# A change to a kernel

A Trainium2 kernel in raw Bass. Each change is traced through the code before it is run; then its result is given, and at the end why.

## The inputs

From the reference program:

~~~python
kernel_name = 'mk_adaln_attn_ffn_d1_seqx_r8_6cc4bd'
~~~

The reference program's inputs, by name, type and shape:

~~~text
x: float32 [128, 32, 512]
itok_B_78_3631: int32 [128]
itok_B_0_7: int32 [128]
itok_B_2182_4065: int32 [128]
_lenS: int32 [128]
L0_cond_log_dt: float32 [32]
L0_cond_C: float32 [32, 64, 2]
L0_cond_log_A_real: float32 [32, 64]
L0_cond_A_imag: float32 [32, 64]
L0_cond_D: float32 [32]
L0_attn_Wq: float32 [512, 512]
L0_attn_bq: float32 [512]
L0_attn_Wk: float32 [256, 512]
L0_attn_bk: float32 [256]
L0_attn_Wv: float32 [256, 512]
L0_attn_bv: float32 [256]
L0_cond2_W_sess: float32 [8, 32, 64]
L0_cond2_b_sess: float32 [8, 64]
L0_cond2_W2: float32 [64, 32]
L0_cond2_b2: float32 [32]
L0_ffn_W_base: float32 [512, 512]
L0_ffn_b_base: float32 [512]
L0_ffn_W_router: float32 [8, 512]
L0_ffn_b_router: float32 [8]
L0_ffn_lora_A: float32 [8, 512, 16]
L0_ffn_lora_B: float32 [8, 16, 512]
~~~

## The kernel

This version passes the check below. Parts that the changes do not touch are left out, as marked.

~~~python
from contextlib import ExitStack
import numpy as np
import concourse.bass as bass
from concourse import mybir
F32 = mybir.dt.float32
F32R = mybir.dt.float32r
I32 = mybir.dt.int32
ALU = mybir.AluOpType
ACT = mybir.ActivationFunctionType
AX = mybir.AxisListType.X
B, T, C = 128, 32, 512
LB = C // 128
NG = 8
GB = B // NG
NU = GB // 4
TOK = GB * T
NMODE = 64
NSESS, HID = 8, 64
NEXP, RANK = 8, 16
KI, KK = 16, 32
PADW = 640
VW = 17
# ... lines 23 to 31 left out
def _cols(table, spec):
    at = 0
    for name, n in spec:
        table[name] = (at, at + n)
        at += n
    return at
SW = _cols(SCOL, [("logs", 64), ("aimag", 32), ("cre", 32), ("cim", 32), ("dskip", 32), ("bsess", NSESS),
                  ("turn", 3), ("angle", 3), ("lpos", LB), ("cpos", 1), ("kvec", KK), ("ivec", KI)])
PW = _cols(PCOL, [("bq", 4), ("bk", 2), ("b2", 32), ("brout", NEXP), ("bv", 256), ("bbase", C)])
CW = _cols(CCOL, [("evenodd", 2), ("own", 4), ("causal", T), ("chan", LB), ("ident", 128)])
IW = _cols(ICOL, [("length", B), ("sid_bc", 32), ("chans", 32), ("seq", B), ("sid_ph", 64)])
def wait(eng, sem, value):
    if isinstance(value, int) and value <= 0:
        return
    eng.wait_ge(sem, value)
def adaln_attn_ffn(nc, xT, xN, early, pk, cst, ints, wq, wk, wv, wsess, w2, wbase, wsmall, lorab, out, kpad, yspill, vrows):
    with ExitStack() as ctx:
        def sb(name, shape, dt=F32):
            return ctx.enter_context(nc.sbuf_tensor(name, shape, dt))
        def sem(name):
            return ctx.enter_context(nc.semaphore(name))
        P_ = sb("params", [128, PW])
        K_ = sb("consts", [128, CW])
        wq_s = [sb(f"wq_{n}", [128, LB, C], F32R) for n in ("hi", "lo")]
# ... lines 56 to 63 stand in the diff
        w2bd = sb("w2bd", [128, 64])
        bsel = sb("bsel", [128, 64])
        wbd = [sb(f"wbd_{n}", [128, NU, 256], F32R) for n in ("hi", "lo")]
        y_hi = sb("y_hi", [128, LB, TOK], F32R)
        y_lo = sb("y_lo", [128, LB, TOK], F32R)
        c2T_hi = sb("c2T_hi", [128, 2, LB, 128], F32R)
        c2T_lo = sb("c2T_lo", [128, 2, LB, 128], F32R)
        q_st = sb("q_st", [128, 4, TOK])
        k_st = sb("k_st", [128, 2, TOK])
        v_st = sb("v_st", [128, NU, 2, 8 * VW])
        kbd = sb("kbd", [128, 2, 4, TOK])
        vbd = sb("vbd", [128, 2, 4, 4, 8 * VW])
        big = sb("big", [128, 16384])
        yT = big[:, :].rearrange("p (l b h) -> p l b h", l=LB, b=B)
        yG = big[:, :].rearrange("p (l g t) -> p l g t", l=LB, g=NG)
        S = big[:, 0:2048].rearrange("p (s n) -> p s n", s=2)
        ET = big[:, 2048:4096].rearrange("p (s n) -> p s n", s=2)
        x1 = big[:, 4096:6144].rearrange("p (u n) -> p u n", u=NU)
        xg = big[:, 6144:8192].rearrange("p (u n) -> p u n", u=NU)
        c2s = big[:, 8192:9216].rearrange("p (s n) -> p s n", s=2)
        hsm = big[:, 9216:9760].rearrange("p (u n) -> p u n", u=NU)
        rt = big[:, 9760:10016].rearrange("p (m n) -> p m n", m=8)
        rinv = big[:, 10016:10048].rearrange("p (f m) -> p f m", f=2)
        rmax = big[:, 10048:10112].rearrange("p (s m) -> p s m", s=2)
        ohg = big[:, 10112:10144].rearrange("p (s u) -> p s u", s=NSESS)
        bsg = big[:, 10144:10152]
# ... lines 90 to 100 stand in the diff
        modes = kbd[:, :, :, :].rearrange("p a b c -> p (a b c)")
        ang = vbd[:, :, :, :, :].rearrange("p a b c d -> p (a b c d)")
        L_ = big[:, 0:512]
        R_ = big[:, 512:1536]
        zrow = big[0:32, 1536:1664]
        If = big[:, 1664:1664 + IW]
        wstage = big[:, 2048:8736]
        E_ = big[:, 8736:8736 + SW]
        I_ = big[:, 9216:9216 + IW].bitcast(I32)
        btmp = big[:, 9664:9728]
        chans = big[:, 9728:9760]
        toep = [modes[:, C * k:C * k + C] for k in range(4)]
        xs = [q_st[:, k, :] for k in range(4)]
        toep_s = [[t[:, k, :, :].rearrange("p c n -> p (c n)") for k in range(2)]
                  + [w[:, 2 * k:2 * k + 2, :].rearrange("p u n -> p (u n)") for k in range(2)]
                  for t, w in zip((c2T_hi, c2T_lo), wbd)]
        xs_s = (y_hi, y_lo)
        lmask = k_st[:, 0, :].rearrange("p (l b) -> p l b", l=LB)
        ps = [ctx.enter_context(nc.psum_tensor(f"ps{i}", [128, 512], F32)) for i in range(8)]
        def par(name, lo=0, hi=128):
            a, b = PCOL[name]
            return P_[lo:hi, a:b]
        def con(name, lo=0, hi=128):
            a, b = CCOL[name]
            return K_[lo:hi, a:b]
        def ear(name, lo=0, hi=128):
            a, b = SCOL[name]
            return E_[lo:hi, a:b]
# ... lines 129 to 147 stand in the diff
        stored = [sem(f"stored{u}") for u in range(NU)]
        NV, NU_ = 32 * KK, 32 * KI
        v0, u0, u1, end = 96, 96 + NV, 96 + NV + NU_, 96 + NV + 2 * NU_
        th = modes[:, 0:96]
        thV = modes[:, 96:96 + NV]
        thU = modes[:, 96 + NV:96 + NV + NU_]
        expV = modes[:, 1632:1632 + NV]
# ... lines 155 to 157 left out
        tmpa = big[:, 10240:10240 + end]
        ucr = big[:, 12800:12800 + NU_]
        uci = big[:, 13312:13312 + NU_]
# ... lines 161 to 164 left out
        def small2(n):
            return tU[:, 32 * n:32 * n + 64]
        def over_n(a, n):
            return a.rearrange("p (h o) -> p h o", o=1).broadcast_to([128, 32, n])
        def outer(eng, o, a, vec, n):
            return eng.tensor_tensor(o.rearrange("p (h n) -> p h n", h=32), over_n(a, n),
                                     ear(vec).rearrange("p (o n) -> p o n", o=1).broadcast_to([128, 32, n]), ALU.mult)
# ... lines 172 to 184 stand in the diff
        def chunk_of(j, kind, n):
            return chunks(j).index((kind, n))
        block = ctx.enter_context(nc.Block())
        @block.sync
        def _(sp):
            sp.dma_start(E_[:, :], early).then_inc(early_in, 16)
            sp.dma_start(I_[:, :], ints).then_inc(ints_in, 16)
            for w, staged, _split in weights:
                sp.dma_start(staged, w).then_inc(weights_in, 16)
            sp.dma_start(K_[:, :], cst).then_inc(params_in, 16)
            sp.dma_start(P_[:, :], pk).then_inc(params_in, 16)
            def load_x(t, k):
                if not isinstance(t, int) or t > 0:
                    sp.wait_ge(xlo_made, 4 * t + k - 3)
                    sp.wait_ge(ints_in, 16)
# ... lines 200 to 206 stand in the diff
            sp.wait_ge(conv_taken, 32)
            for g in range(2, NG):
                sp.dma_start(yspill[g], yG[:, :, g, :]).then_inc(y_spilled, 16)
            def place_k(j, waits):
                if waits:
                    wait(sp, scores_done, 8 * j)
                wait(sp, qk_taken, 6 * j + (6 if waits else 2))
                for e in range(2):
                    for r in range(4):
                        p = 64 * e + 16 * r
                        sp.dma_start(kbd[p:p + 16, :, r, :], k_st[p:p + 16, :, :]).then_inc(kbd_in, 16)
            def store_v(j):
                sp.wait_ge(v_taken, 4 * j + 4)
                sp.wait_ge(ints_in, 16)
                sp.dma_start(vrows[j].rearrange("u b k e w -> (b k) u e w"), v_st[:, :, :, :]).then_inc(v_stored, 16)
            def place_v(j, u):
                wait(sp, v_stored, 16 * j + 16)
                wait(sp, attn_done, 2 * (4 * j + u) - 2)
                sp.wait_ge(ints_in, 16)
                for ge in range(4):
                    sp.dma_start(vbd[32 * ge:32 * ge + 32, u % 2, :, ge, :],
                                 vrows[j, u, :, :, ge % 2, :].rearrange("b k w -> k b w")).then_inc(vbd_in[u % 2], 16)
            def load_y(j):
# ... lines 230 to 238 stand in the diff
            for u in range(NU):
                sp.dma_start(xg[:, u, :], xN[0, :, u, :]).then_inc(x_in, 16)
            def group(i, more_y, more):
                place_v(i, 2); place_v(i, 3)
                if more:
                    place_k(i + 1, True)
                    store_v(i + 1)
# ... lines 246 to 248 left out
                for u in range(NU):
                    sp.wait_ge(out_taken, 4 * i + u + 1)
                    sp.wait_ge(ints_in, 16)
                    sp.dma_start(out[i, :, u, :], xg[:, u, :]).then_inc(stored[u], 16)
                if more:
                    for u in range(NU):
                        sp.wait_ge(stored[u], 16 * i + 16)
                        sp.wait_ge(ints_in, 16)
                        sp.dma_start(xg[:, u, :], xN[i + 1, :, u, :]).then_inc(x_in, 16)
            group(0, True, True)
            with sp.Fori(1, 6) as i:
# ... lines 260 to 262 left out
            for u in range(NU):
                sp.wait_ge(stored[u], 16 * NG)
        @block.tensor
        def _(pe):
            pe.wait_ge(modes_ready, 1)
            for h in range(32):
                mm = pe.matmul(ps[6 + h // 16][0:KI, h % 16 * KK:(h % 16 + 1) * KK], L_[:, h * KI:(h + 1) * KI],
                               R_[:, h * KK:(h + 1) * KK], start=True, stop=True)
            mm.then_inc(kern_done, 1)
            def conv(t, k):
                pe.wait_ge(tlo_made, 4 * t + k + 1)
                pe.wait_ge(xlo_made, 4 * t + k + 1)
                if not isinstance(t, int) or t > 0:
                    pe.wait_ge(conv_taken, 4 * t + k - 3)
                for d in range(LB):
                    for m, (a, x) in enumerate(products(toep_s, xs_s)):
                        mm = pe.matmul(ps[k][:, 128 * d:512], a[k][:, 128 * d:128 * d + 128],
                                       x[:, k, 0:512 - 128 * d], start=(d == 0 and m == 0),
                                       stop=(d == LB - 1 and m == 2))
                mm.then_inc(conv_done, 1)
            for k in range(4):
                conv(0, k)
            with pe.Fori(1, 8) as t:
                for k in range(4):
                    conv(t, k)
            def project(j, c):
                kind, n = chunks(j)[c]
# ... lines 290 to 296 stand in the diff
                    else:
                        pe.wait_ge(qk_taken, 6 * j + taken_before(j, c - 1, "qk"))
                a = 128 * n
                for l in range(LB):
                    if c == 0:
                        pe.wait_ge(ylo_made, LB * j + l + 1)
                    for m, (w, y) in enumerate(products({"q": wq_s, "k": wk_s, "v": wv_s}[kind], (y_hi, y_lo))):
                        f = dict(start=(l == 0 and m == 0), stop=(l == LB - 1 and m == 2))
                        if kind == "v":
                            mm = pe.matmul(bank[:, 0:256], y[:, l, a:a + 128], w[:, l, :], **f)
                        else:
                            mm = pe.matmul(bank[:, :], w[:, l, a:a + 128], y[:, l, :], **f)
                mm.then_inc(proj_done, 1)
            def scores(i, u):
                n = 4 * i + u
                if u == 0:
                    pe.wait_ge(qbd_made, 8 * i + 8)
                    pe.wait_ge(kbd_in, 16 * 8 * (i + 1))
                    wait(pe, c2_biased, 4 * i)
                for k in range(2):
                    wait(pe, scores_taken, 2 * n + k - 1)
                    for b in (4 * u + 2 * k, 4 * u + 2 * k + 1):
                        for f in range(2):
                            at = 256 * (b % 2) + 128 * f
                            mm = pe.matmul(ps[k][:, at:at + 128], qbd[f][:, b, :, :],
                                           kbd[:, f, :, 32 * b:32 * b + 32], start=True, stop=True)
                    mm.then_inc(scores_done, 1)
            def attend(i, u):
                n = 4 * i + u
                pe.wait_ge(vbd_in[u % 2], 16 * 4 * (2 * i + u // 2 + 1))
                if u == 0:
                    wait(pe, out_taken, 4 * i)
                pe.wait_ge(transposed, n + 1)
                for f in range(2):
                    wait(pe, norm_taken, 2 * n + f - 1)
                    for b in range(4):
                        for r in range(4):
                            at = 256 * b + 128 * f + 32 * r
                            v = (4 * f + r) * VW
                            mm = pe.matmul(ps[2 + f][32 * b:32 * b + 32, 68 * r:68 * r + 68],
                                           ET[:, u % 2, at:at + 32], vbd[:, u % 2, b, :, v:v + VW],
                                           start=True, stop=True)
                    mm.then_inc(attn_done, 1)
            def cond_h(i, u):
                n = 4 * i + u
                pe.wait_ge(x1lo_made, n + 1)
                if u == 0:
                    pe.wait_ge(wbd_made, 4 * i + 4)
                for p in range(2):
                    wait(pe, gelu_done, 2 * n + p - 1)
                    for m, (w, x) in enumerate(products(wbd, (x1_hi[u], x1_lo[u]))):
                        mm = pe.matmul(ps[6 + p][:, :], w[:, u, 128 * p:128 * p + 128], x,
                                       start=(m == 0), stop=(m == 2))
                    mm.then_inc(h_done, 1)
            def cond_out(i, u):
                n = 4 * i + u
                pe.wait_ge(gelu_done, 2 * n + 2)
                if u == 0:
                    pe.wait_ge(scores_taken, 8 * i + 8)
                wait(pe, c2_biased, n - 1)
                for c in range(LB):
                    for p in range(2):
                        mm = pe.matmul(ps[u % 2][:, 128 * c + 64 * p:128 * c + 64 * p + 64],
                                       gel[:, u % 2, p, 128 * c:128 * c + 128], w2bd[:, :], start=True, stop=True)
# ... lines 361 to 375 stand in the diff
                if u == 0:
# ... lines 377 to 382 stand in the diff
                                       start=(c == 0 and m == 0), stop=False)
                mm.then_inc(base_done, 1)
            def turn_h(i):
                pe.wait_ge(hw_made, i + 1)
                pe.wait_ge(small_taken, 4 * i + 4)
                for u in range(NU):
                    mm = pe.transpose(ps[4][:, 128 * u:128 * u + 128], hw[:, u, :], con("ident"))
# ... lines 390 to 397 stand in the diff
                        project(i + 1, c)
                A(0)
                scores(i, 1); A(1); attend(i, 0); A(2)
                scores(i, 2); A(3); attend(i, 1); A(4)
                scores(i, 3); A(5); attend(i, 2); A(6); A(7); A(8); A(9)
                attend(i, 3)
                for k in range(NU + 3):
# ... lines 405 to 412 left out
                base(i, 2); base(i, 3)
                turn_h(i)
                if not last:
                    scores(i + 1, 0)
                for u in range(NU):
                    expert(i, u)
            pe.wait_ge(lo_made, len(weights))
# ... lines 420 to 426 stand in the diff
            with pe.Fori(1, 7) as i:
                group(i)
            group(7, last=True)
        @block.scalar
        def _(act):
            for q in range(4):
                act.dma_start(wall_s[32 * q:32 * q + 32, :, :], wsess).then_inc(wsess_in, 16)
            act.wait_ge(w2_zero, 1)
            for p in range(2):
                act.dma_start(w2bd[64 * p:64 * p + 64, 32 * p:32 * p + 32], w2).then_inc(w2_in, 16)
# ... lines 437 to 443 left out
            for n, (_w, staged, (hi, _lo)) in enumerate(weights):
                act.wait_ge(weights_in, 16 * len(weights))
                act.activation(hi[:, :, :], staged, ACT.Copy).then_inc(hi_made, 1)
# ... lines 447 to 450 left out
            act.dma_start(kpad[:, 127:127 + C].rearrange("h (i k) -> i h k", k=KK),
                          ksb.rearrange("i (h k) -> i h k", k=KK)).then_inc(kpad_in, 16)
            act.wait_ge(kpad_in, 32)
            def load_toep(t, k, first=False):
# ... lines 455 to 457 left out
                rows = bass.AP(kpad.tensor, (4 * t + k) * PADW + kpad.offset, [[1, 128], [1, C]])
                act.dma_start(toep[k], rows).then_inc(toep_in[k], 16)
            def conv_hi(t, k, load=True):
                h = 4 * t + k
                act.wait_ge(toep_in[k], 16 * t + 16)
                wait(act, conv_done, h - 3)
                act.activation(toep_s[0][k], toep[k], ACT.Copy).then_inc(thi_made, 1)
                act.wait_ge(xs_in[k], 16 * t + 16)
                act.activation(xs_s[0][:, k, :], xs[k], ACT.Copy).then_inc(xhi_made, 1)
# ... lines 467 to 473 left out
                for k in range(4):
                    conv_hi(t, k)
            for k in range(4):
                conv_hi(7, k, load=k == 0)
            def take(j, c):
                kind, n = chunks(j)[c]
# ... lines 480 to 485 stand in the diff
                act.activation(staging[:, n, :], ps[4 + c % 2][:, :], ACT.Identity,
                               bias=bias[:, n:n + 1]).then_inc(qk_taken, 1)
            def expo(i, u):
                act.wait_ge(shifted, 4 * i + u + 1)
                act.activation(S[:, u % 2, :], S[:, u % 2, :], ACT.Exp, scale=SCALE).then_inc(exp_done, 1)
            def gelu(i, u, p):
                n = 4 * i + u
                wait(act, c2_done, n - 1)
                act.wait_ge(h_done, 2 * n + p + 1)
                act.activation(gel[:, u % 2, p, :], ps[6 + p][:, :], ACT.Gelu,
                               bias=bsg[:, 2 * u + p:2 * u + p + 1]).then_inc(gelu_done, 1)
# ... lines 497 to 503 stand in the diff
                act.activation(x1_hi[u], x1[:, u, :], ACT.Copy).then_inc(x1hi_made, 1)
            def c2_high(i, u):
                n = 4 * i + u
                wait(act, base_done, n - 1)
                act.wait_ge(c2_masked, n + 1)
                act.activation(c2T_hi[:, u % 2, :, :], c2s[:, u % 2, :].rearrange("p (c n) -> p c n", c=LB),
                               ACT.Copy).then_inc(c2hi_made, 1)
            def take_small(i, u):
                act.wait_ge(small_done, 4 * i + u + 1)
# ... lines 513 to 522 stand in the diff
                        take(i + 1, c)
                expo(i, 0); A(0)
                expo(i, 1); A(2)
                expo(i, 2); A(4)
                expo(i, 3); x1_high(i, 0, last); x1_high(i, 1, last)
                A(6); A(8); A(9)
                x1_high(i, 2, last)
# ... lines 530 to 541 left out
            def split_hi(j):
                here = isinstance(j, int) and j < 2
                if here:
                    wait(act, proj_done, 10 * j)
                else:
                    act.wait_ge(y_in, 16 * (j - 1))
                for l in range(LB):
                    src = yG[:, l, j, :] if here else y_lo[:, l, :].bitcast(F32)
                    act.activation(y_hi[:, l, :], src, ACT.Copy).then_inc(yhi_made, 1)
            act.wait_ge(conv_taken, 32)
            split_hi(0)
            act.wait_ge(params_in, 32)
            for c, (kind, _n) in enumerate(chunks(0)):
                if kind != "v":
# ... lines 556 to 563 left out
        def _(pool):
            steps = [0]
            def step(ins):
                steps[0] += 1
                ins.then_inc(pool_step, 1)
                pool.wait_ge(pool_step, steps[0])
            pool.memset(w2bd[:, :], 0.0).then_inc(w2_zero, 1)
# ... lines 571 to 588 left out
            mul(nr, nr, t0, ALU.subtract)
# ... lines 590 to 594 left out
            mul(t0, t1, t0, ALU.subtract)
# ... lines 596 to 598 left out
            mul(t0, t0, small(2))
            mul(t1, t1, small(3))
            pool.wait_ge(exps_made, 2)
            eU = expU.rearrange("p (h n) -> p h n", h=32)
            pool.tensor_tensor(ucr.rearrange("p (h n) -> p h n", h=32), eU, over_n(t0, KI), ALU.mult).then_inc(coef_made, 1)
            pool.tensor_tensor(uci.rearrange("p (h n) -> p h n", h=32), eU, over_n(t1, KI), ALU.mult).then_inc(coef_made, 1)
# ... lines 605 to 610 stand in the diff
                pool.wait_ge(thi_made, h + 1)
                pool.tensor_tensor(toep_s[1][k], toep[k], toep_s[0][k].bitcast(F32),
                                   ALU.subtract).then_inc(tlo_made, 1)
            for k in range(4):
                conv_lo(0, k)
            with pool.Fori(1, 8) as t:
                for k in range(4):
                    conv_lo(t, k)
            pool.wait_ge(kpad_in, 32)
# ... lines 620 to 626 stand in the diff
                    pool.tensor_tensor(y_lo[:, l, :], y_lo[:, l, :].bitcast(F32), y_hi[:, l, :].bitcast(F32),
                                       ALU.subtract).then_inc(ylo_made, 1)
            def residual(i, u):
                n = 4 * i + u
                if u == 0:
                    pool.wait_ge(x_in, 64 * i + 64)
                pool.wait_ge(norm_taken, 2 * n + 2)
                pool.tensor_tensor(x1[:, u, :], x1[:, u, :], xg[:, u, :], ALU.add).then_inc(x1_made, 1)
                pool.wait_ge(x1_made, n + 1)
# ... lines 636 to 641 stand in the diff
                    k[0] += 1
                    ins.then_inc(cond_step, 1)
                    pool.wait_ge(cond_step, NSTEP * i + k[0])
                then(pool.tensor_copy(ohg[:, :, :], ohs[:, :, bass.ds(4 * i, 4)]))
                for m in range(NSESS):
                    then(pool.tensor_tensor(wtmp if m else wacc, wall_s[:, m:m + 1, :].broadcast_to([128, NU, HID]),
                                            ohg[:, m, :].rearrange("p (u o) -> p u o", o=1).broadcast_to([128, NU, HID]),
                                            ALU.mult))
                    if m:
                        then(pool.tensor_tensor(wacc, wacc, wtmp, ALU.add))
                assert k[0] == NSTEP
                own = con("own").rearrange("p (b o) -> p b o", o=1).broadcast_to([128, 4, HID])
                for u in range(NU):
                    w = wacc[:, u:u + 1, :].broadcast_to([128, 4, HID])
                    pool.tensor_tensor(wbd[0][:, u, :].rearrange("p (b n) -> p b n", b=4), w, own, ALU.mult).then_inc(wbd_part, 1)
                    pool.tensor_tensor(wdiag[:, u, :].rearrange("p (b n) -> p b n", b=4), w, own, ALU.mult).then_inc(wbd_part, 1)
                for u in range(NU):
                    pool.wait_ge(wbd_part, 8 * i + 2 * u + 2)
                    pool.tensor_tensor(wbd[1][:, u, :], wdiag[:, u, :], wbd[0][:, u, :].bitcast(F32),
                                       ALU.subtract).then_inc(wbd_made, 1)
# ... lines 662 to 666 left out
                tables(i)
                for u in range(1, NU):
                    residual(i, u)
                if not last:
                    conditions(i + 1)
                if more_y:
                    split_lo(i + 2)
# ... lines 674 to 680 stand in the diff
                group(i, True)
            group(6)
            group(7, last=True)
        @block.vector
        def _(dve):
            steps = [0]
            def step(ins):
                steps[0] += 1
                ins.then_inc(dve_step, 1)
                dve.wait_ge(dve_step, steps[0])
# ... lines 691 to 699 left out
            dve.wait_ge(early_in, 16)
# ... lines 701 to 703 left out
            ts(N_, N_, MAGIC, ALU.subtract)
# ... lines 705 to 721 left out
            def reduce_angles(lo, hi, parts):
                for a, q, _w, b, e in parts:
                    ts(tmpa[:, b:e], a, INV2PI, ALU.mult, q, ALU.add)
                ts(tmpa[:, lo:hi], tmpa[:, lo:hi], MAGIC, ALU.add)
                ts(tmpa[:, lo:hi], tmpa[:, lo:hi], MAGIC, ALU.subtract)
                for a, _q, _w, b, e in parts:
                    stt(red[:, b:e], tmpa[:, b:e], -TP1, a, ALU.mult, ALU.add)
                stt(red[:, lo:hi], tmpa[:, lo:hi], -TP2, red[:, lo:hi], ALU.mult, ALU.add)
                for _a, _q, w, b, e in parts:
                    ts(red[:, b:e], red[:, b:e], w, ALU.add, PI_LO, ALU.min)
                dve.tensor_scalar(red[:, lo:hi], red[:, lo:hi], -PI_LO, None, ALU.max).then_inc(angles_made, 1)
# ... lines 733 to 755 left out
            dve.tensor_tensor(L_, L_, tmpa[:, 0:NU_], ALU.add).then_inc(modes_ready, 1)
            dve.wait_ge(kern_done, 1)
            step(dve.tensor_copy(ksb[:, 0:512], ps[6][0:KI, :]))
            step(dve.tensor_copy(ksb[:, 512:1024], ps[7][0:KI, :]))
            k0 = ksb[0:1, :].rearrange("p (h k) -> p h k", h=32)[:, :, 0]
            dve.tensor_tensor(k0, k0, ear("dskip", 0, 1), ALU.add).then_inc(kern_sb, 1)
            dve.wait_ge(ints_in, 16)
# ... lines 763 to 767 left out
            for k in range(NSESS):
                dve.scalar_tensor_tensor(out=ohs[:, k, :], in0=num("sid_bc"), scalar=float(k), in1=cm,
                                         op0=ALU.is_equal, op1=ALU.mult).then_inc(setup, 1)
            bs = ear("bsess")
            for k in range(NSESS):
# ... lines 773 to 776 left out
            dve.tensor_copy(seqs[:, :], num("seq")).then_inc(setup, 1)
            def take_conv(t, k):
# ... lines 779 to 781 left out
                o = yT[:, :, :, h] if isinstance(t, int) else yT[:, :, :, bass.ds(h, 1)].rearrange("p l b o -> p l (b o)")
                dve.tensor_tensor(o, ps[k][:, :].rearrange("p (l b) -> p l b", l=LB), lmask[:, :, :],
                                  ALU.mult).then_inc(conv_taken, 1)
            dve.wait_ge(setup, NSESS + 1)
            dve.wait_ge(lo_made, len(weights))
            def x_lo(t, k):
                h = 4 * t + k
                wait(dve, conv_done, h - 3)
                dve.wait_ge(xhi_made, h + 1)
                dve.tensor_tensor(xs_s[1][:, k, :], xs[k], xs_s[0][:, k, :].bitcast(F32), ALU.subtract).then_inc(xlo_made, 1)
# ... lines 792 to 801 left out
            def take_v(j, u):
                c = chunk_of(j, "v", u)
                dve.wait_ge(proj_done, 10 * j + c + 1)
                if u == 0:
                    wait(dve, v_stored, 16 * j)
                dve.tensor_tensor(v_st[:, u, :, :].rearrange("p e (k w) -> p (e k) w", w=VW)[:, :, 0:16],
                                  ps[4 + c % 2][:, 0:256].rearrange("p (k w) -> p k w", w=16),
                                  par("bv").rearrange("p (k w) -> p k w", w=16), ALU.add).then_inc(v_taken, 1)
            def spread_q(j, waits, halves=(0, 1)):
                if waits:
                    wait(dve, scores_done, 8 * j)
                else:
                    dve.wait_ge(y_spilled, 16 * (NG - 2))
                for g in halves:
                    wait(dve, qk_taken, 6 * j + (4 if waits else 4 + 2 * g))
                    for f in range(2):
                        for e in range(2):
                            dve.tensor_scalar(qbd[f][:, :, 2 * g + e, :],
                                              q_st[:, 2 * g + f, :].rearrange("p (b t) -> p b t", b=GB),
                                              con("evenodd")[:, e:e + 1], None, ALU.mult).then_inc(qbd_made, 1)
            def soft(i, u):
                n = 4 * i + u
                Su = S[:, u % 2, :]
                for k in range(2):
                    dve.wait_ge(scores_done, 2 * n + k + 1)
                    dve.tensor_tensor(Su[:, 512 * k:512 * k + 512].rearrange("p (m n) -> p m n", n=T),
                                      ps[k][:, :].rearrange("p (m n) -> p m n", n=T), causal,
                                      ALU.add).then_inc(scores_taken, 1)
                dve.wait_ge(scores_taken, 2 * n + 2)
                S3 = Su.rearrange("p (m n) -> p m n", n=T)
                dve.tensor_reduce(rmax[:, u % 2, :], S3, AX, ALU.max).then_inc(row_max, 1)
                dve.wait_ge(row_max, n + 1)
                dve.tensor_tensor(S3, S3, rmax[:, u % 2, :].rearrange("p (m o) -> p m o", o=1).broadcast_to([128, 32, T]),
                                  ALU.subtract).then_inc(shifted, 1)
            def turn_p(i, u):
                n = 4 * i + u
# ... lines 838 to 844 stand in the diff
                for f in range(2):
                    dve.wait_ge(attn_done, 2 * n + f + 1)
                    pv = ps[2 + f][:, 0:16 * VW].rearrange("p (m w) -> p m w", w=VW)
                    dve.reciprocal(rinv[:, f, :], pv[:, :, 16]).then_inc(rsum_inv, 1)
                    if f == 0:
                        wait(dve, x1hi_made, 4 * i)
                        wait(dve, x1lo_made, 4 * i)
                        wait(dve, xb_made, 4 * i)
# ... lines 853 to 857 left out
            def x1_low(i, u):
                n = 4 * i + u
                dve.wait_ge(x1hi_made, n + 1)
                dve.tensor_tensor(x1_lo[u], x1[:, u, :], x1_hi[u].bitcast(F32),
                                  ALU.subtract).then_inc(x1lo_made, 1)
            def find_within(i):
                dve.wait_ge(tables_made, 2 * i + 2)
                for c in range(LB):
                    dve.tensor_scalar(within[:, c, :], seqg[:, :], con("chan")[:, c:c + 1], None,
                                      ALU.is_gt).then_inc(within_made, 1)
            def c2_values(i, u):
# ... lines 869 to 874 stand in the diff
                                  ALU.add).then_inc(c2_biased, 1)
                if u == 0:
                    dve.wait_ge(within_made, 4 * i + 4)
                dve.wait_ge(c2_biased, n + 1)
                rows4 = c2s[:, u % 2, :].rearrange("p (c b s) -> p c b s", c=LB, s=T)
                dve.tensor_tensor(rows4, rows4, within[:, :, 4 * u:4 * u + 4].rearrange("p c (b o) -> p c b o", o=1)
                                  .broadcast_to([128, LB, 4, T]), ALU.mult).then_inc(c2_masked, 1)
            def c2_low(i, u):
                n = 4 * i + u
                dve.wait_ge(c2hi_made, n + 1)
                dve.tensor_tensor(c2T_lo[:, u % 2, :, :], c2s[:, u % 2, :].rearrange("p (c n) -> p c n", c=LB),
                                  c2T_hi[:, u % 2, :, :].bitcast(F32), ALU.subtract).then_inc(c2lo_made, 1)
            def split_lo(j):
                for l in range(LB):
                    dve.wait_ge(yhi_made, LB * j + l + 1)
                    dve.tensor_tensor(y_lo[:, l, :], yG[:, l, j, :], y_hi[:, l, :].bitcast(F32),
                                      ALU.subtract).then_inc(ylo_made, 1)
            NR = 12
            def route(i):
                k = [0]
                def r(ins):
                    k[0] += 1
                    ins.then_inc(router_step, 1)
                    dve.wait_ge(router_step, NR * i + k[0])
# ... lines 899 to 910 left out
                dve.wait_ge(small_taken, 4 * i + 4)
# ... lines 912 to 926 left out
            def weigh(i):
                z, zt, tau = rt[:, 0, :], rt[:, 7, :], rt[:, 6, 0:NU]
                dve.tensor_tensor(zt.rearrange("p (u e) -> p u e", u=NU), z.rearrange("p (u e) -> p u e", u=NU),
                                  tau.rearrange("p (u o) -> p u o", o=1).broadcast_to([128, NU, NEXP]),
                                  ALU.subtract).then_inc(row_zt, 1)
                dve.wait_ge(row_zt, 2 * i + 1)
                dve.tensor_scalar(zt, zt, 0.0, None, ALU.max).then_inc(row_zt, 1)
                wait(dve, hwT_done, i)
                dve.wait_ge(row_zt, 2 * i + 2)
                dve.tensor_tensor(hw[:, :, :].rearrange("p u (e r) -> p u e r", e=NEXP),
# ... lines 937 to 942 stand in the diff
                dve.wait_ge(xb_made, n + 1)
                dve.tensor_tensor(xg[:, u, :], [ps[2], ps[3], ps[6], ps[7]][u][:, :], xg[:, u, :],
                                  ALU.add).then_inc(out_taken, 1)
            def group(i, last=False):
                def V(u):
                    if not last:
                        take_v(i + 1, u)
# ... lines 950 to 959 left out
                x1_low(i, 3)
                for u in range(NU):
                    c2_values(i, u)
                    if u:
                        c2_low(i, u - 1)
                    if not last and u < 2:
                        spread_q(i + 1, True, (u,))
# ... lines 967 to 981 stand in the diff
            group(0)
            with dve.Fori(1, 7) as i:
                group(i)
            group(7, last=True)
def kernel(x, itok_B_78_3631, itok_B_0_7, itok_B_2182_4065, _lenS, L0_cond_log_dt, L0_cond_C, L0_cond_log_A_real,
           L0_cond_A_imag, L0_cond_D, L0_attn_Wq, L0_attn_bq, L0_attn_Wk, L0_attn_bk, L0_attn_Wv, L0_attn_bv,
           L0_cond2_W_sess, L0_cond2_b_sess, L0_cond2_W2, L0_cond2_b2, L0_ffn_W_base, L0_ffn_b_base,
# ... lines 989 to 995 left out
    pi = np.arange(C).reshape(2, 2, 2, 4, 16).transpose(1, 3, 0, 2, 4).reshape(-1)
# ... lines 997 to 1001 left out
    xT = c_(x.reshape(B, T, LB, 128)[:, :, :, ::-1].transpose(1, 3, 2, 0).reshape(T, 128, C))
    xN = c_(x[:, :, pi].reshape(NG, NU, 4 * T, C).transpose(0, 2, 1, 3))
# ... lines 1004 to 1025 left out
    ints = c_(np.concatenate([rows(itok_B_78_3631), by_bc(sid), by_bc(_lenS), rows(itok_B_2182_4065),
                              np.repeat(sid.reshape(64, 2).T, HID, 0)], 1))
# ... lines 1028 to 1031 left out
    wv = blocks(np.asarray(L0_attn_Wv).reshape(2, 2, 4, 16, C).transpose(1, 0, 2, 3, 4).reshape(256, C).T)
    wsess = c_(np.asarray(L0_cond2_W_sess).transpose(1, 0, 2))
    wbase = blocks(np.asarray(L0_ffn_W_base)[pi][:, pi].T)
    la = np.asarray(L0_ffn_lora_A)[:, pi].transpose(1, 0, 2).reshape(C, 128)
    wsmall = blocks(np.concatenate([np.asarray(L0_ffn_W_router)[:, pi].T, la], 1))
    lorab = c_(np.asarray(L0_ffn_lora_B).reshape(128, C)[:, pi])
    nc = _bacc.Bacc("TRN2", target_bir_lowering=False, num_devices=1)
    arrays, args = {}, []
    for name, a in (("xT", xT), ("xN", xN), ("early", early), ("pk", pk), ("cst", cst), ("ints", ints), ("wq", wq), ("wk", wk),
                    ("wv", wv), ("wsess", wsess), ("w2", c_(np.asarray(L0_cond2_W2))), ("wbase", wbase),
                    ("wsmall", wsmall), ("lorab", lorab)):
        arrays[name] = a
        args.append(nc.dram_tensor(name, a.shape, _mybir.dt.from_np(a.dtype), kind="ExternalInput").ap())
    out = nc.dram_tensor("out", (NG, 128, NU, C), _mybir.dt.float32, kind="ExternalOutput").ap()
    kpad = nc.dram_tensor("kpad", (32, PADW), _mybir.dt.float32, kind="Internal").ap()
    yspill = nc.dram_tensor("yspill", (NG, 128, LB, TOK), _mybir.dt.float32, kind="Internal").ap()
    vrows = nc.dram_tensor("vrows", (NG, NU, 4, T, 2, 8 * VW), _mybir.dt.float32, kind="Internal").ap()
    adaln_attn_ffn(nc, *args, out, kpad, yspill, vrows)
    r = _run(nc, [arrays], core_ids=[0])
    o = np.asarray(r.results[0]["out"]).transpose(0, 2, 1, 3).reshape(B, T, C)
    inv = np.empty_like(pi)
    inv[pi] = np.arange(C)
    return c_(o[:, :, inv])
~~~

## The check

Each version is built for the chip and then run in the instruction-level simulator with its race detector on. The run must end, and the outputs must be finite and agree with the reference within bounds. A version can fail by a data race, a semaphore race, a deadlock, NaN or inf, wrong values, a read of memory that it has not written, or a refusal by the build. The simulator fills memory that was never written with NaN and refuses most reads of bytes that still belong to an earlier tile.

## Change 1, to the kernel above

~~~diff
--- before.py
+++ after.py
@@ -56,8 +56,8 @@
         wk_s = [sb(f"wk_{n}", [128, LB, 256], F32R) for n in ("hi", "lo")]
         wv_s = [sb(f"wv_{n}", [128, LB, 256], F32R) for n in ("hi", "lo")]
         wbase_s = [sb(f"wbase_{n}", [128, LB, C], F32R) for n in ("hi", "lo")]
-        wsmall_s = [sb(f"wsmall_{n}", [128, LB, 136], F32R) for n in ("hi", "lo")]
-        lorab_s = sb("lorab_s", [128, C])
+        wsmall_s = sb("wsmall_s", [128, LB, 136])
+        lorab_s = [sb(f"lorab_{n}", [128, 1, C], F32R) for n in ("hi", "lo")]
         wall_s = sb("wall_s", [128, NSESS, HID])
         ohs = sb("ohs", [128, NSESS, NG * NU])
         seqs = sb("seqs", [128, B])
@@ -90,11 +90,13 @@
         seqg = big[:, 10152:10168]
         within = big[:, 10168:10232].rearrange("p (c b) -> p c b", c=LB)
         gel = big[:, 12288:14336].rearrange("p (s q n) -> p s q n", s=2, q=2)
-        wacc, wtmp = (big[:, a:a + NU * HID].rearrange("p (u n) -> p u n", u=NU) for a in (2048, 2304))
-        wdiag = big[:, 2560:3584].rearrange("p (u n) -> p u n", u=NU)
+        def session_tiles(at):
+            return [at[:, a:b].rearrange("p (u n) -> p u n", u=NU) for a, b in ((0, 256), (256, 512), (512, 1536))]
+        made_in_ET = session_tiles(big[:, 2048:4096])
+        made_in_q = session_tiles(q_st[:, :, :].rearrange("p a b -> p (a b)")[:, 512:2048])
         qbd = [big[:, a:a + 2048].rearrange("p (b q t) -> p b q t", b=GB, q=4) for a in (10240, 14336)]
         hw = c2s[:, 0, :].rearrange("p (u n) -> p u n", u=NU)
-        hwT = c2s[:, 1, :].rearrange("p (u n) -> p u n", u=NU)
+        hwT = [c2[:, 0, :, :] for c2 in (c2T_hi, c2T_lo)]
         pair = c2s[:, 1, :].rearrange("p (s n) -> p s n", s=2)
         x1_hi, x1_lo = ([c2[:, k, :, :].rearrange("p c n -> p (c n)") for k in range(2)] + [y[:, k, :] for k in range(2)]
                         for c2, y in ((c2T_hi, y_hi), (c2T_lo, y_lo)))
@@ -129,19 +131,19 @@
         def num(name):
             a, b = ICOL[name]
             return If[:, a:b]
-        names = """early_in params_in ints_in wsess_in w2_in weights_in lorab_in hi_made lo_made setup dve_step w2_zero pool_step
+        names = """early_in params_in ints_in wsess_in w2_in weights_in wsmall_in hi_made lo_made setup dve_step w2_zero pool_step
             modes_made grown tanh_made exps_made divided angles_made sines_made coef_made modes_ready kern_done kern_sb kpad_in
             thi_made tlo_made xhi_made xlo_made conv_done conv_taken y_spilled y_in yhi_made ylo_made proj_done qk_taken v_taken qbd_made kbd_in v_stored preset
             scores_done scores_taken row_max shifted exp_done transposed attn_done rsum_inv norm_taken
             x_in x1_made x1hi_made x1lo_made xb_made cond_step wbd_part tables_made wbd_made h_done gelu_done within_made c2_done c2_biased c2_masked c2hi_made c2lo_made
-            base_done small_done small_taken row_zt router_step hw_made hwT_done hwT_taken out_done out_taken""".split()
+            base_done small_done small_taken row_zt router_step hw_made hwT_done hwT_hi hwT_lo out_done out_taken""".split()
         s = {n: sem(n) for n in names}
-        (early_in, params_in, ints_in, wsess_in, w2_in, weights_in, lorab_in, hi_made, lo_made, setup, dve_step, w2_zero, pool_step,
+        (early_in, params_in, ints_in, wsess_in, w2_in, weights_in, wsmall_in, hi_made, lo_made, setup, dve_step, w2_zero, pool_step,
          modes_made, grown, tanh_made, exps_made, divided, angles_made, sines_made, coef_made, modes_ready, kern_done, kern_sb, kpad_in,
          thi_made, tlo_made, xhi_made, xlo_made, conv_done, conv_taken, y_spilled, y_in, yhi_made, ylo_made, proj_done, qk_taken, v_taken, qbd_made, kbd_in, v_stored, preset,
          scores_done, scores_taken, row_max, shifted, exp_done, transposed, attn_done, rsum_inv, norm_taken,
          x_in, x1_made, x1hi_made, x1lo_made, xb_made, cond_step, wbd_part, tables_made, wbd_made, h_done, gelu_done, within_made, c2_done, c2_biased, c2_masked, c2hi_made, c2lo_made,
-         base_done, small_done, small_taken, row_zt, router_step, hw_made, hwT_done, hwT_taken, out_done, out_taken) = [s[n] for n in names]
+         base_done, small_done, small_taken, row_zt, router_step, hw_made, hwT_done, hwT_hi, hwT_lo, out_done, out_taken) = [s[n] for n in names]
         toep_in = [sem(f"toep_in{k}") for k in range(4)]
         xs_in = [sem(f"xs_in{k}") for k in range(4)]
         vbd_in = [sem(f"vbd_in{k}") for k in range(2)]
@@ -172,13 +174,13 @@
         def stage_of(lo, n):
             return wstage[:, lo:lo + n].rearrange("p (l n) -> p l n", l=LB)
         weights = [(wq, stage_of(0, 2048), wq_s), (wk, stage_of(2048, 1024), wk_s), (wv, stage_of(3072, 1024), wv_s),
-                   (wbase, stage_of(4096, 2048), wbase_s), (wsmall, stage_of(6144, 544), wsmall_s)]
+                   (wbase, stage_of(4096, 2048), wbase_s), (lorab.rearrange("p (l n) -> p l n", l=1), wstage[:, 6144:6656].rearrange("p (l n) -> p l n", l=1), lorab_s)]
         def products(hi_lo_a, hi_lo_b):
             (ah, al), (bh, bl) = hi_lo_a, hi_lo_b
             return (ah, bh), (ah, bl), (al, bh)
         def chunks(j):
             if isinstance(j, int) and j == 0:
-                return [("k", 0), ("k", 1)] + [("v", n) for n in range(NU)] + [("q", n) for n in range(4)]
+                return [("k", 0), ("k", 1), ("v", 0), ("v", 1)] + [("q", n) for n in range(4)] + [("v", 2), ("v", 3)]
             return [("q", 0), ("v", 0), ("q", 1), ("v", 1), ("q", 2), ("v", 2), ("q", 3), ("v", 3), ("k", 0), ("k", 1)]
         def taken_before(j, c, kinds):
             return sum(kind in kinds for kind, _n in chunks(j)[:c])
@@ -200,7 +202,7 @@
                 sp.dma_start(xs[k], xT[4 * t + k]).then_inc(xs_in[k], 16)
             for k in range(4):
                 load_x(0, k)
-            sp.dma_start(lorab_s[:, :], lorab).then_inc(lorab_in, 16)
+            sp.dma_start(wsmall_s[:, :, :], wsmall).then_inc(wsmall_in, 16)
             with sp.Fori(1, 8) as t:
                 for k in range(4):
                     load_x(t, k)
@@ -230,9 +232,8 @@
                 wait(sp, h_done, 8 * (j - 1))
                 sp.wait_ge(y_spilled, 16 * (NG - 2))
                 sp.dma_start(y_lo[:, :, :].bitcast(F32), yspill[j]).then_inc(y_in, 16)
-            sp.wait_ge(preset, 2)
+            sp.wait_ge(preset, 3)
             place_k(0, False)
-            sp.wait_ge(preset, 3)
             store_v(0)
             place_v(0, 0); place_v(0, 1)
             sp.wait_ge(y_spilled, 16 * (NG - 2))
@@ -290,7 +291,7 @@
                 bank = ps[4 + c % 2]
                 if c == 0:
                     wait(pe, small_taken, 4 * (j - 1))
-                    wait(pe, hwT_taken, j - 1)
+                    wait(pe, hwT_lo, j - 1)
                 elif c >= 2:
                     if chunks(j)[c - 2][0] == "v":
                         pe.wait_ge(v_taken, 4 * j + taken_before(j, c - 1, "v"))
@@ -361,15 +362,14 @@
                 mm.then_inc(c2_done, 1)
             def router_lora(i, u, last):
                 n = 4 * i + u
-                pe.wait_ge(c2lo_made, n + 1)
+                pe.wait_ge(c2_masked, n + 1)
                 if u < 2:
                     pe.wait_ge(qk_taken, 6 * i + (6 if last else 12))
                 else:
                     pe.wait_ge(small_taken, n - 1)
                 for c in range(LB):
-                    for m, (a, w) in enumerate(products((c2T_hi, c2T_lo), wsmall_s)):
-                        mm = pe.matmul(ps[4 + u % 2][:, 0:136], a[:, u % 2, c, :], w[:, c, :],
-                                       start=(c == 0 and m == 0), stop=(c == LB - 1 and m == 2))
+                    mm = pe.matmul(ps[4 + u % 2][:, 0:136], c2s[:, u % 2, 128 * c:128 * c + 128], wsmall_s[:, c, :],
+                                   start=(c == 0), stop=(c == LB - 1))
                 mm.then_inc(small_done, 1)
             out_bank = [ps[2], ps[3], ps[6], ps[7]]
             def base(i, u):
@@ -377,6 +377,7 @@
                     pe.wait_ge(norm_taken, 8 * i + 8)
                 if u == 2:
                     pe.wait_ge(gelu_done, 8 * i + 8)
+                pe.wait_ge(c2lo_made, 4 * i + u + 1)
                 for c in range(LB):
                     for m, (a, w) in enumerate(products((c2T_hi, c2T_lo), wbase_s)):
                         mm = pe.matmul(out_bank[u][:, :], a[:, u % 2, c, :], w[:, c, :],
@@ -390,8 +391,10 @@
                 mm.then_inc(hwT_done, 1)
             def expert(i, u):
                 if u == 0:
-                    pe.wait_ge(hwT_taken, i + 1)
-                pe.matmul(out_bank[u][:, :], hwT[:, u, :], lorab_s[:, :], start=False, stop=True).then_inc(out_done, 1)
+                    pe.wait_ge(hwT_lo, i + 1)
+                for m, (a, w) in enumerate(products(hwT, lorab_s)):
+                    mm = pe.matmul(out_bank[u][:, :], a[:, u, :], w[:, 0, :], start=False, stop=(m == 2))
+                mm.then_inc(out_done, 1)
             def group(i, last=False):
                 def A(c):
                     if not last:
@@ -420,7 +423,7 @@
             for c in range(10):
                 project(0, c)
             pe.wait_ge(w2_in, 32)
-            pe.wait_ge(lorab_in, 16)
+            pe.wait_ge(wsmall_in, 16)
             pe.wait_ge(params_in, 32)
             scores(0, 0)
             group(0)
@@ -480,6 +483,8 @@
                 act.wait_ge(proj_done, 10 * j + c + 1)
                 if (kind, n) == ("q", 0):
                     wait(act, qbd_made, 8 * j)
+                if (kind, n) == ("q", 1) and isinstance(j, int) and j == 0:
+                    act.wait_ge(wbd_made, NU)
                 if (kind, n) == ("k", 0):
                     wait(act, kbd_in, 16 * 8 * j)
                 staging, bias = (q_st, par("bq")) if kind == "q" else (k_st, par("bk"))
@@ -497,7 +502,7 @@
             def x1_high(i, u, last):
                 n = 4 * i + u
                 if u < 2:
-                    wait(act, base_done, 4 * i)
+                    wait(act, out_done, 4 * i)
                 else:
                     act.wait_ge(proj_done, 10 * i + (10 if last else 20))
                 act.wait_ge(x1_made, n + 1)
@@ -513,10 +518,9 @@
                 wait(act, hw_made, i)
                 act.activation(hsm[:, u, :], ps[4 + u % 2][:, 0:136], ACT.Copy).then_inc(small_taken, 1)
             def take_hw(i):
+                act.wait_ge(base_done, 4 * i + 3)
                 act.wait_ge(hwT_done, i + 1)
-                wait(act, out_done, 4 * i)
-                act.activation(hwT[:, :, :], ps[4][:, :].rearrange("p (u n) -> p u n", u=NU),
-                               ACT.Copy).then_inc(hwT_taken, 1)
+                act.activation(hwT[0], ps[4][:, :].rearrange("p (u n) -> p u n", u=NU), ACT.Copy).then_inc(hwT_hi, 1)
             def group(i, more_y=True, last=False):
                 def A(c):
                     if not last:
@@ -605,6 +609,8 @@
             for n, (_w, staged, (hi, lo)) in enumerate(weights):
                 pool.wait_ge(hi_made, n + 1)
                 pool.tensor_tensor(lo[:, :, :], staged, hi[:, :, :].bitcast(F32), ALU.subtract).then_inc(lo_made, 1)
+            pool.wait_ge(modes_ready, 1)
+            pool.memset(vbd[:, :, :, :, :], 0.0).then_inc(preset, 1)
             def conv_lo(t, k):
                 h = 4 * t + k
                 wait(pool, conv_done, h - 3)
@@ -620,7 +626,6 @@
             pool.memset(v_st[:, :, :, :], 1.0).then_inc(preset, 1)
             pool.wait_ge(tlo_made, 32)
             pool.memset(kbd[:, :, :, :], 0.0).then_inc(preset, 1)
-            pool.memset(vbd[:, :, :, :, :], 0.0).then_inc(preset, 1)
             def split_lo(j):
                 for l in range(LB):
                     pool.wait_ge(yhi_made, LB * j + l + 1)
@@ -636,6 +641,7 @@
                 pool.tensor_tensor(xg[:, u, :], x1[:, u, :], par("bbase"), ALU.add).then_inc(xb_made, 1)
             NSTEP = 2 * NSESS
             def conditions(i):
+                wacc, wtmp, wdiag = made_in_q if isinstance(i, int) and i == 0 else made_in_ET
                 k = [0]
                 wait(pool, h_done, 8 * i)
                 def then(ins):
@@ -674,7 +680,7 @@
             pool.wait_ge(setup, NSESS + 1)
             pool.wait_ge(wsess_in, 64)
             pool.wait_ge(params_in, 32)
-            pool.wait_ge(y_spilled, 16 * (NG - 2))
+            pool.wait_ge(conv_taken, 32)
             conditions(0)
             group(0, True)
             with pool.Fori(1, 6) as i:
@@ -838,7 +844,7 @@
                 dve.wait_ge(exp_done, n + 1)
                 wait(dve, attn_done, 2 * n - 2)
                 if u < 2:
-                    dve.wait_ge(wbd_made, 4 * i + 4)
+                    wait(dve, wbd_made, 4 * i + 4)
                 dve.transpose(ET[:, u % 2, :], S[:, u % 2, :]).then_inc(transposed, 1)
             def normalise(i, u):
                 n = 4 * i + u
@@ -869,6 +875,7 @@
                 n = 4 * i + u
                 rows = c2s[:, u % 2, :].rearrange("p (m s) -> p m s", s=T)
                 wait(dve, c2lo_made, n - 1)
+                wait(dve, small_done, n - 1)
                 dve.wait_ge(c2_done, n + 1)
                 dve.tensor_tensor(rows, ps[u % 2][:, :].rearrange("p (m s) -> p m s", s=T),
                                   par("b2").rearrange("p (o s) -> p o s", o=1).broadcast_to([128, 16, T]),
@@ -937,6 +944,10 @@
                                   hsm[:, :, NEXP:136].rearrange("p u (e r) -> p u e r", e=NEXP),
                                   zt.rearrange("p (u e o) -> p u e o", u=NU, o=1).broadcast_to([128, NU, NEXP, RANK]),
                                   ALU.mult).then_inc(hw_made, 1)
+            def hw_low(i):
+                dve.wait_ge(hwT_hi, i + 1)
+                dve.tensor_tensor(hwT[1], ps[4][:, :].rearrange("p (u n) -> p u n", u=NU), hwT[0].bitcast(F32),
+                                  ALU.subtract).then_inc(hwT_lo, 1)
             def final(i, u):
                 n = 4 * i + u
                 dve.wait_ge(out_done, n + 1)
@@ -967,15 +978,16 @@
                 c2_low(i, NU - 1)
                 route(i)
                 weigh(i)
+                hw_low(i)
                 if not last:
                     soft(i + 1, 0)
                 for u in range(NU):
                     final(i, u)
             split_lo(0)
-            dve.wait_ge(preset, 1)
-            for u in range(NU):
-                take_v(0, u)
+            dve.wait_ge(preset, 2)
+            take_v(0, 0); take_v(0, 1)
             spread_q(0, False)
+            take_v(0, 2); take_v(0, 3)
             split_lo(1)
             dve.wait_ge(ylo_made, 2 * LB)
             soft(0, 0)
~~~

### Trace

1. Hunks in order.
- `wsmall_s` becomes one F32 tile; `lorab_s` becomes a hi/lo F32R pair.
- `wacc/wtmp/wdiag` come from `made_in_ET` (`big[:, 2048:3584]`) or `made_in_q` (flat `q_st` 512:2048); `hwT` moves to slot 0 of `c2T_hi/lo`.
- Semaphores: `lorab_in`→`wsmall_in`; `hwT_taken`→`hwT_hi`, `hwT_lo`.
- `weights[4]` is `lorab`, staged at `wstage[:, 6144:6656]`.
- `chunks(0)` reordered.
- SP: loads `wsmall_s`; `preset >= 3` before `place_k(0)`.
- PE: `project` waits `hwT_lo`; `router_lora` reads `c2s` after `c2_masked`; `base` waits `c2lo_made`; `expert` has three matmuls; `wsmall_in`.
- ACT: `take` q1 waits `wbd_made`; `x1_high` waits `out_done`; `take_hw` writes `hwT[0]`.
- Pool: `vbd` memset moved before `conv_lo`; `conditions(0)` uses `made_in_q` and waits `conv_taken >= 32` instead of `y_spilled`.
- DVE: `turn_p` uses `wait`; `c2_values` waits `small_done`; new `hw_low`; prologue reordered, `preset >= 2`.

2. Space and operands. Removed: 2·544·4 + 2048 = 6400 B. Added: 2176 + 4096 = 6272 B, so SBUF shrinks. Staging ends at 6656 < 6688. The staged DMA is F32→F32 and ACT casts to F32R. `router_lora` has two F32 operands; `expert` has F32R `hwT` and `lorab_s`; `hw_low` has one PSUM input. `wsmall_s` is written by SP and covered by `pe.wait_ge(wsmall_in, 16)`; `lorab_s` is covered by `pe.wait_ge(lo_made, len(weights))`. Shapes agree: hwT [128,4,128] against the `ps[4]` view with u=4.

3. `vbd` memset against `ang`, which aliases `vbd`. Are `ang` readers done? `modes_ready` is raised by `dve.tensor_tensor(L_, L_, tmpa..., ALU.add)`, the last instruction of the mode preparation. Several users of `ang` (among them those in lines 155-157, 447-450, 733-755) are left out, so only this much is seen: the memset follows the final product of that chain. Its neighbour, the last `lo` subtraction, touches other tiles.

4. `preset`. Increments are now vbd, v_st, kbd. `sp.wait_ge(preset, 3)` needs all three. `dve.wait_ge(preset, 2)` must mean v_st is set; all increments come from Pool, and vbd's was issued long before, while kbd's follows `tlo_made >= 32`. The passing code's wait for 1 had the same shape: the v_st increment is counted in queue position. No other engine increments it, so 2 names the v_st memset.

5. `chunks(0)`: c0 k0, c1 k1, c2 v0, c3 v1, c4-7 q0-3, c8 v2, c9 v3. Bank is `ps[4 + c % 2]`. Waits: c2 qk≥1; c3 qk≥2; c4 v≥1; c5 v≥2; c6 `taken_before(0,5)`=3; c7 4; c8 `taken_before(0,7,"qk")`=5 (k0,k1,q0,q1,q2; c6 is q2 in ps4); c9 6. Each frees the right bank. `spread_q(0, False)`: g=0 waits qk≥4 (q0,q1), g=1 qk≥6. `place_k(0)` waits qk≥2, the two k chunks.

6. Deadlock in the prologue? ACT's take of q1 waits `wbd_made >= 4`, from `conditions(0)`, which needs `setup`, `wsess_in`, `params_in`, `conv_taken`, none depending on projection. DVE: take_v 0,1, then `spread_q` needs qk≥6, needing c7, needing qk≥4, needing Pool only. c8, c9 then complete and take_v 2,3 follow. SP spills after `conv_taken >= 32`, before `preset`. No cycle.

7. `made_in_q` bytes: flat 512:2048 are `q_st[:, 1..3, :]`, alias `xs[1..3]`. Earlier readers: ACT `xs_s[0]` copy and DVE `x_lo`. `conv_taken >= 32` follows `conv_done` 32, which follows `xlo_made >= 32`, which follows `xhi_made`. Ordered. Later writer: take q1 after `wbd_made >= 4`, which comes after the last `wdiag` read; q2, q3 follow on ACT; q0 writes flat 0:512, disjoint. Nothing of `big` is written through these tiles.

8. What went with `pool.wait_ge(y_spilled, ...)`? `conditions(0)` begins `pool.tensor_copy(ohg...)`, and `ohg = big[:, 10112:10144]`, still in `big`. `yG` is (l, g, t) with stride 4096 per l, 512 per g. 10112 − 8192 = 1920, so l=2, g=3, t 384:416. Group 3 is spilled by `sp.dma_start(yspill[g], yG[:, :, g, :]).then_inc(y_spilled, 16)` for g in 2..7, issued after `sp.wait_ge(conv_taken, 32)`, the same event that now releases Pool. Does any earlier Pool wait imply the spill? `kpad_in`, `tlo_made >= 32`, `setup`, `wsess_in`, `params_in`: all precede or are unrelated to it. `wait(pool, h_done, 0)` emits nothing. The Trainium skill page "DMA: Bandwidth & Descriptors" states that only the DMA's full semaphore count shows completion, and Pool no longer waits for it. Pool's write of `ohg` and the DMA's read of `yG[:, 2, 3, 384:416]` are unordered.

9. Is `ohg` indeed the `big` view in `conditions`? The diff rebinds only `wacc, wtmp, wdiag`; the line `then(pool.tensor_copy(ohg[:, :, :], ohs[...]))` is unchanged. No printed line between the new wait and `conditions(0)` adds an edge. The missing order exists on every schedule. If the write lands first, group 3's y would also be corrupt, but the conflicting access comes first. `tables(0)` (lines 662-666 left out) targets `bsg`/`seqg` at 10144:10168, also group 3; its waits are not visible.

10. `hwT` in `c2T` slot 0. Last readers: base(i,0), base(i,2); `take_hw` waits `base_done >= 4i+3`, and `hw_low` follows via `hwT_hi`. Earlier writers `c2_high(i,2)`, `c2_low(i,2)` precede base(i,2) through `c2lo_made >= 4i+3`. Next writers: `x1_high(i+1, 0)` waits `out_done >= 4(i+1)`, all experts; `x1_low` follows `x1hi_made`. i=0: waits vanish; i=7: 31 ≤ 32. `ps[4]` is read by ACT then DVE in sequence through `hwT_hi`.

11. `ps[4]` reuse: `project(j, 0)` waits `hwT_lo >= j-1`; j=i+1 runs in group i after `hw_low(i-1)` raised it to i. DVE's `hw_low(i)` precedes `soft(i+1, 0)` and needs only `turn_h(i)`, which PE issues before `scores(i+1,0)` and `expert`. The position of `take_hw` on ACT is in omitted lines.

12. `c2s` reads by `router_lora(i,u)`: rewritten by `c2_values(n+2)`, with `small_done >= (n+2)-1 = n+1`, covering it. `hw` in slot 0: `weigh` follows `small_taken >= 4i+4` in `route`. `pair` in slot 1 is written in omitted `route` lines. `expert` with `start=False` continues base's open group in its own bank; `stop` on m=2. `turn_p` values are ≥4, so unchanged.

13. Weighing. The projection, `hwT`, `c2s` and `preset` changes close on printed lines. The fault met first is step 8: right after convolution ends, Pool writes `ohg` inside `yG` group 3 while SP's spill DMA reads it, with no ordering on any schedule. The forecast is a data race on `big`; wrong values would rank behind it.

Verdict before the run: it fails with a data race (chance of passing: 6 in 100).

### Result

The version failed with a data race.

~~~text
RaceCondition: Single-core race (core 0)
READ(big) without proper synchronization with prior op WRITE(big) which is Pool instruction #71, but this READ is only synchronized with Pool instructions through #68. The current op is SDMA packets on HWDGE queue of SP (qSPDynamicHW) engines 0,1,2,3,4,5,6,7,8,9,10,11,12,13,14,15 (#43 on engine 0).
Prior Instruction I-2958 :  PL TensorCopy wait:S[conv_taken]>=32 out=[dt.float32@big_set+10112:[[16384, 128], [1, 32]]] in=[dt.float32@ohs_set:[[256, 128], [32, 8], [1, 4]]]  update:S[cond_step]++1
Current Instruction I-117 :  SP DMACopy out=[dt.float32@yspill_set+786432:[[512, 512], [1, 1], [1, 512]]] in=[dt.float32@big_set+1536:[[16384, 128], [4096, 4], [1, 512]]] queue=qSPDynamicHW mode=Copy oob_is_err=True cce_op=AluOpType.bypass single_packet=False ant_dge_precooked=False  update:S[y_spilled]+=16
~~~

## Trying a fix

Step 8 found it: Pool's TensorCopy into big+10112, waiting only conv_taken>=32, is unordered with SP's spill from big+1536, group 3. A repair must separate ohg from the spilled bytes; a tile of its own does that and keeps conditions(0) ahead of the spill.

~~~diff
--- before.py
+++ after.py
@@ -86,5 +86,5 @@
         rinv = big[:, 10016:10048].rearrange("p (f m) -> p f m", f=2)
         rmax = big[:, 10048:10112].rearrange("p (s m) -> p s m", s=2)
-        ohg = big[:, 10112:10144].rearrange("p (s u) -> p s u", s=NSESS)
+        ohg = sb("ohg", [128, NSESS * NU])[:, :].rearrange("p (s u) -> p s u", s=NSESS)
         bsg = big[:, 10144:10152]
         seqg = big[:, 10152:10168]
~~~

Pool's early writes then touch ohg, q_st and wbd, none of them in big. The tile costs 128 B per partition, exactly what change 1 freed (6400 - 6272), so the total equals the passing kernel's. The main risk is tables(0), whose omitted lines write bsg and seqg in group 3; likely they follow residual(0, 0), whose norm_taken wait comes after spread_q's y_spilled wait. Other late faults in the hwT changes remain possible. Chance of passing: 80 in 100.

The patched version passed the check.

The run confirms that moving `ohg` out of `big` clears the race; the patched version was not run on a chip. The patch cures the fault: the copy and the spill no longer share bytes, and no order was added. It gives up the 128 bytes per partition that the change had freed, and no part of the change or overlap. The forecast's order for `tables(0)` was guessed from left-out lines. Separating the bytes was not the only repair: the old `y_spilled` wait before `conditions(0)` would also order the copy after the spill. Nor does the patch put `conditions(0)` ahead of the spill: `conv_taken >= 32` releases both, in no order between them.

## Why change 1 failed

The passing kernel's `pool.wait_ge(y_spilled, 16 * (NG - 2))` held this copy until all six spills had landed. The Trainium skill page "DMA: Bandwidth & Descriptors" gives the rule: once a DMA has been issued, its completion semaphore at the full count is what shows that the transfer is done, and Pool no longer waited for it.

A chip can be harmed: if the copy lands before the DMA reads, wrong values go to `yspill[3]`, and `load_y` later reloads them (not run).

The trace in hindsight. Step 8 decided it, with the right cause. Step 10's "i=0: waits vanish" is false: at i=0 `take_hw` waits `base_done >= 3` and `x1_high(1, 0)` waits `out_done >= 4`; only `x1_high(0, u < 2)` loses its `out_done` wait.

Steps 3, 9 (`tables(0)`), 11 (position of `take_hw`) and 12 (`pair` written in `route`) rested on left-out lines. Step 13's "close on printed lines" is therefore false for the `hwT` and `c2s` changes. Step 11's "needs only `turn_h(i)`" is also too strong: `hw_low(i)` waits `hwT_hi`, which `take_hw(i)` raises on ACT. The patched version keeps `bsg` and `seqg` in `big` and keeps the moved `vbd` memset. The simulator found no race there, likely through lines that are not printed, and that settles nothing about the chip.

To carry over. When a wait on a spill DMA's completion semaphore is replaced by an earlier event, list every tile that the released code writes, and test each view of the shared buffer against the DMA's source offsets, including the views that were not relocated.
